# A change to a kernel

A Trainium2 kernel in Tile. Each change is traced through the code before it is run; then its result is given, and at the end why.

## The inputs

From the reference program:

~~~python
kernel_name = 'mk_adaln_d2_jaxref_r8_3e0628'
~~~

The reference program's inputs, by name, type and shape:

~~~text
L0_attn_x: float32 [8, 512, 128]
L0_attn_w: float32 [128]
L0_attn_u: float32 [128]
L0_attn_time_mix_k: float32 [1, 1, 128]
L0_attn_time_mix_v: float32 [1, 1, 128]
L0_attn_time_mix_r: float32 [1, 1, 128]
L0_attn_Wk: float32 [128, 128]
L0_attn_Wv: float32 [128, 128]
L0_attn_Wr: float32 [128, 128]
L0_attn_Wo: float32 [128, 128]
L0_ffn_weight: float32 [128, 128]
L0_ffn_bias: float32 [128]
L0_c: float32 [8, 128]
L0_wmod: float32 [128, 768]
L1_attn_w_cq: float32 [128, 96]
L1_attn_g_qnorm: float32 [96]
L1_attn_w_dq_nope: float32 [96, 512]
L1_attn_w_dq_rope: float32 [96, 1024]
L1_attn_w_ckv: float32 [128, 32]
L1_attn_g_kvnorm: float32 [32]
L1_attn_w_dk_nope: float32 [32, 512]
L1_attn_w_dv: float32 [32, 512]
L1_attn_w_krope: float32 [128, 64]
L1_attn_w_imp: float32 [128, 1]
L1_attn_w_selk: float32 [128, 1536]
L1_attn_w_selv: float32 [128, 512]
L1_attn_w_wink: float32 [128, 1536]
L1_attn_w_winv: float32 [128, 512]
L1_attn_w_gate: float32 [128, 3]
L1_attn_w_proj: float32 [512, 128]
L1_ffn_wf: float32 [128, 128]
L1_ffn_uf: float32 [128, 128]
L1_ffn_bf: float32 [128]
L1_ffn_wi: float32 [128, 128]
L1_ffn_ui: float32 [128, 128]
L1_ffn_bi: float32 [128]
L1_ffn_wc: float32 [128, 128]
L1_ffn_uc: float32 [128, 128]
L1_ffn_bc: float32 [128]
L1_ffn_wo: float32 [128, 128]
L1_ffn_uo: float32 [128, 128]
L1_ffn_bo: float32 [128]
L1_ffn_in_c: float32 [128]
L1_c: float32 [8, 128]
L1_wmod: float32 [128, 768]
~~~

## The kernel

This version passes the check below. Parts that the changes do not touch are left out, as marked.

~~~python
# ... lines 1 to 5 stand in the diff
from concourse import mybir
from concourse.masks import make_identity
from concourse._compat import with_exitstack
FP = mybir.dt.float32
U32 = mybir.dt.uint32
AF = mybir.ActivationFunctionType
ALU = mybir.AluOpType
AX = mybir.AxisListType
PSUM = bass.MemoryType.PSUM
B, T, D = 8, 512, 128
NC = T // 128
H, NOPE, ROPE, VD = 16, 32, 64, 32
HD = NOPE + ROPE
HALF = ROPE // 2
HG = 4
NG = H // HG
QL, KVL = 96, 32
KEEP = 32
# ... lines 24 to 29 left out
B_COLS = [("wc", 128), ("woT0", 128), ("wmodb", 256), ("wd", 1536), ("g", 1), ("g4", 1), ("wkr", 64), ("wimp", 1), ("wgate", 3), ("wselk", 1536),
          ("wselv", 512), ("wwink", 1536), ("wwinv", 512), ("wproj", 512),
          ("cos", NC * HALF), ("sin", NC * HALF), ("ranks", KEEP)]
C_COLS = [("wfT", 128), ("ufT", 128), ("wiT", 128), ("uiT", 128), ("wcT", 128), ("ucT", 128), ("woT", 128),
          ("uoT", 128), ("bf", 1), ("bi", 1), ("bc", 1), ("bo", 1), ("inc", 1)]
def _width(cols):
    return sum(n for _, n in cols)
def _views(t, cols):
    out, at = {}, 0
    for name, n in cols:
        out[name] = t[:, at : at + n]
        at += n
    return out
@with_exitstack
def adaln_kernel(ctx: ExitStack, tc: tile.TileContext, x, pa, pb, pc, out):
# ... lines 45 to 51 stand in the diff
    ident = const.tile([128, 128], FP, name="ident")
    wabs = const.tile([QL, H * KVL], FP, name="wabs")
    mask = const.tile([128, T], FP, name="mask")
    wmix = {n: [const.tile([128, 128], FP, name=f"{n}{i}") for i in range(2)] for n in ("wkT", "wvT", "wrT")}
    wn, u, nu = (const.tile([128, 1], FP, name=n) for n in ("wn", "u", "nu"))
    rep = const.tile([128, 128], FP, name="rep")
    wqT = const.tile([128, 128], FP, name="wqT")
# ... lines 59 to 67 stand in the diff
        for _ in range(4):
            V.scalar_tensor_tensor(t, dst, -0.5, dst, ALU.mult, ALU.mult)
            V.tensor_tensor(t, t, v, ALU.mult)
            V.scalar_tensor_tensor(dst, t, 1.5, dst, ALU.add, ALU.mult)
    def ln_norm(dst, b, key):
# ... lines 73 to 93 stand in the diff
        V.tensor_reduce(am, src, AX.X, ALU.max, apply_absolute_value=True)
        sc = small.tile([128, nb], FP, name=f"sc_{key}", tag="sc")
        V.tensor_scalar(sc, am, 1.0 / 7.5, 1e-30, ALU.mult, ALU.max)
        rc = small.tile([128, nb], FP, name=f"rc_{key}", tag="rc")
        V.reciprocal(rc, sc)
        z = tmp("z")
        V.tensor_tensor(z, src, rc.unsqueeze(2).to_broadcast([128, nb, 32]), ALU.mult)
        e = tmp("e")
        V.tensor_scalar(e.bitcast(U32), z.bitcast(U32), 0x7F800000, None, ALU.bitwise_and)
# ... lines 103 to 105 left out
        V.tensor_scalar(m2, e, 1.0, 1.5 * 2.0**20 + 0.125, ALU.max, ALU.mult)
        q1 = tmp("q1")
        V.tensor_tensor(q1, z, m1, ALU.add)
        V.tensor_tensor(q1, q1, m1, ALU.subtract)
        q2 = tmp("q2")
        G.tensor_tensor(q2, z, m2, ALU.add)
        G.tensor_tensor(q2, q2, m2, ALU.subtract)
        V.tensor_tensor(q1, q1, q2, ALU.min)
        V.tensor_tensor(dst, q1, sc.unsqueeze(2).to_broadcast([128, nb, 32]), ALU.mult)
# ... lines 115 to 122 stand in the diff
        make_identity(nc, ident)
        for l in range(2):
            c_in = WA[f"cT{l}"]
            sg = p1.tile([128, B], FP, name=f"sg{l}")
            S.activation(sg, c_in, AF.Tanh, scale=0.5)
            si = sil0 if l == 0 else p1.tile([128, B], FP, name="sil1")
            V.tensor_scalar(sg, sg, 0.5, 0.5, ALU.mult, ALU.add)
            V.tensor_tensor(si, sg, c_in, ALU.mult)
            ps = pp.tile([128, 6, B], FP, name=f"modps{l}", tag="modps")
            for j in range(6):
                PE.matmul(ps[:, j, :], lhsT=WA[f"wmod{l}"][:, j * 128 : (j + 1) * 128], rhs=si, start=True, stop=True)
# ... lines 134 to 154 left out
        mx_quantize(
            wq, WA["fw"].rearrange("p (n k) -> p n k", k=32), 4,
            lambda n: p1.tile([128, 4, 32], FP, name=f"q{n}_w"), "w",
# ... lines 158 to 162 left out
        ps = pp.tile([QL, H * KVL], FP, name="foldp", tag="foldp")
# ... lines 164 to 172 left out
        S.activation(wabs, ps, AF.Copy, scale=gq)
# ... lines 174 to 184 left out
    cosT = WB["cos"].rearrange("p (c f) -> p c f", f=HALF)
    sinT = WB["sin"].rearrange("p (c f) -> p c f", f=HALF)
    wq_n = wd[0:QL, 0:512]
    wq_r = wd[0:QL, 512:1536].rearrange("k (h d) -> k h d", d=ROPE)
    wv_1 = wd[QL:128, 0:512]
    ww_n = WB["wwink"][:, 0:512]
    ww_r = WB["wwink"][:, 512:1536].rearrange("k (h d) -> k h d", d=ROPE)
    ws_n = WB["wselk"][:, 0:512]
    ws_r = WB["wselk"][:, 512:1536].rearrange("k (h d) -> k h d", d=ROPE)
    wproj = WB["wproj"].rearrange("k (g d) -> k g d", d=D)
    main = ctx.enter_context(ExitStack())
    enter = main.enter_context
# ... lines 197 to 203 stand in the diff
    pi = enter(tc.tile_pool(name="l1i", bufs=1))
    pu = enter(tc.tile_pool(name="l1u", bufs=4))
    ps_s = enter(tc.tile_pool(name="ps_s", bufs=1, space=PSUM))
    ps_t = enter(tc.tile_pool(name="ps_t", bufs=2, space=PSUM))
    ps_o = enter(tc.tile_pool(name="ps_o", bufs=1, space=PSUM))
    ps_p = enter(tc.tile_pool(name="ps_p", bufs=1, space=PSUM))
    def work(i, shape, name):
        return pw.tile(shape, FP, name=name, tag=f"w{i}")
# ... lines 212 to 219 stand in the diff
        G.memset(hT[:, 0:1], 0.0)
# ... lines 221 to 233 stand in the diff
        G.memset(mx[:, 0:1], -1e38)
        V.tensor_tensor_scan(mx[:, 1:], wn.to_broadcast([128, T]), k, -1e38, ALU.add, ALU.max)
        d1 = work(5, [128, T], f"d1_{b}")
        G.tensor_tensor(d1, mx[:, 0:T], mx[:, 1:], ALU.subtract)
        d2 = work(6, [128, T], f"d2_{b}")
        V.tensor_tensor(d2, k, mx[:, 1:], ALU.subtract)
        q = work(0, [128, T], f"q_{b}")
        V.tensor_tensor(q, k, mx[:, 0:T], ALU.subtract)
        S.activation(d1, d1, AF.Exp, bias=wn)
        S.activation(d2, d2, AF.Exp)
        e1 = work(2, [128, T], f"e1_{b}")
        S.activation(e1, q, AF.Relu, bias=u)
        S.activation(e1, e1, AF.Exp, scale=-1.0)
        e2 = q
        S.activation(e2, q, AF.Relu, bias=nu, scale=-1.0)
        S.activation(e2, e2, AF.Exp, scale=-1.0)
# ... lines 250 to 254 left out
        G.memset(bb[:, 0:1], 0.0)
        V.tensor_tensor_scan(aa[:, 1:], d1, ev, 0.0, ALU.mult, ALU.add)
        V.tensor_tensor_scan(bb[:, 1:], d1, d2, 0.0, ALU.mult, ALU.add)
        num = work(8, [128, T], f"num_{b}")
        V.tensor_tensor(num, v, e2, ALU.mult)
        G.tensor_tensor(aa[:, 0:T], aa[:, 0:T], e1, ALU.mult)
        G.tensor_tensor(num, num, aa[:, 0:T], ALU.add)
        den = work(1, [128, T], f"den_{b}")
        V.tensor_tensor(den, bb[:, 0:T], e1, ALU.mult)
        V.tensor_tensor(den, den, e2, ALU.add)
        V.scalar_tensor_tensor(den, er, 1.0, den, ALU.add, ALU.mult)
        for c in range(NC):
# ... lines 267 to 287 stand in the diff
        at = {"z": 2, "e": 3, "m1": 4, "m2": 5, "q1": 6, "q2": 7}
        mx_quantize(
# ... lines 290 to 316 stand in the diff
        G.tensor_tensor(sq, cq, cq, ALU.mult)
        ss = small.tile([128, 2, NC], FP, name=f"ss_{b}", tag="ss")
        for i, (cols, n) in enumerate(((slice(0, QL), QL), (slice(QL, 128), KVL))):
            V.tensor_reduce(ss[:, i, :], sq[:, :, cols], AX.X, ALU.add)
            V.tensor_scalar(ss[:, i, :], ss[:, i, :], 1.0 / n, RMS_EPS, ALU.mult, ALU.add)
        rr = small.tile([128, 2, NC], FP, name=f"rr_{b}", tag="rr")
        rsqrt(rr.rearrange("p k c -> p (k c)"), ss.rearrange("p k c -> p (k c)"), 2 * NC, f"rms{b}")
        V.tensor_tensor(
            cq[:, :, 0:QL], cq[:, :, 0:QL], rr[:, 0, :].unsqueeze(2).to_broadcast([128, NC, QL]), ALU.mult
        )
# ... lines 327 to 350 stand in the diff
        src = s0
        for i in range(KEEP // 8):
            m8 = small.tile([1, 8], FP, name=f"m8_{b}_{i}", tag="m8")
            V.max(m8, src)
            V.match_replace(s1, m8, src, -3.4e38)
            src = s1
        slot = work(5, [1, T], f"slot_{b}")
        V.tensor_tensor(slot, s0, s1, ALU.not_equal)
        ones = work(6, [1, T], f"ones_{b}")
# ... lines 360 to 368 stand in the diff
        V.tensor_tensor(
# ... lines 370 to 389 stand in the diff
        S.activation(h2, tp, AF.Identity, bias=mod1[:, 3, b : b + 1], scale=mod1[:, 4, b : b + 1])
# ... lines 391 to 399 stand in the diff
        f, i, g = gates
        V.scalar_tensor_tensor(f, f, 1.0, cs2, ALU.add, ALU.mult)
        V.scalar_tensor_tensor(i, i, 1.0, g, ALU.add, ALU.mult)
        V.scalar_tensor_tensor(cs2, f, 0.5, i, ALU.mult, ALU.add)
    evac_n = [0]
    def evac(dst, src):
        evac_n[0] += 1
        if evac_n[0] % 2 == 0:
            S.copy(dst, src)
        else:
# ... lines 410 to 542 stand in the diff
        p2 = p1.tile([128, T // 32, KEEP], FP, name=f"p2_{b}_{g}", tag="p2")
        V.transpose(p2.rearrange("p n k -> p (n k)"), sp)
        m2 = pg.tile([128, T // 32], FP, name=f"m2_{b}_{g}", tag="m2")
        V.tensor_reduce(m2, p2, AX.X, ALU.max)
        G.tensor_tensor(p2, p2, m2.unsqueeze(2).to_broadcast([128, T // 32, KEEP]), ALU.subtract)
        S.activation(p2, p2, AF.Exp)
        r2 = pg.tile([128, T // 32], FP, name=f"r2_{b}_{g}", tag="r2")
        V.tensor_reduce(r2, p2, AX.X, ALU.add)
        V.reciprocal(r2, r2)
        G.tensor_tensor(p2, p2, r2.unsqueeze(2).to_broadcast([128, T // 32, KEEP]), ALU.mult)
        pT2 = p1.tile([128, T], FP, name=f"pT2_{b}_{g}", tag="pT2")
        V.transpose(pT2, p2.rearrange("p n k -> p (n k)"))
# ... lines 555 to 561 stand in the diff
        sp = ps_s.tile([128, HG, T], FP, name=f"s_{key}", tag="s")
# ... lines 563 to 573 stand in the diff
        for j in range(HG):
            V.tensor_tensor_reduce(
                out=p[:, j, :], in0=sp[:, j, 0:n], in1=mask[:, T - n :], scale=-1.0, scalar=3.4e38,
                op0=ALU.add, op1=ALU.min, accum_out=nm[:, j : j + 1],
            )
            S.activation(
                p[:, j, :], p[:, j, :], AF.Exp, bias=nm[:, j : j + 1], scale=-1.0, accum_out=rs[:, j : j + 1]
            )
            if j % 2:
                V.reciprocal(rs[:, j - 1 : j + 1], rs[:, j - 1 : j + 1])
                for i in (j - 1, j):
                    G.tensor_scalar(p[:, i, :], p[:, i, :], rs[:, i : i + 1], 1.0, ALU.mult, ALU.mult)
    def weigh(un):
        b, g, a, t = un.b, un.g, un.a, un.t
# ... lines 588 to 685 stand in the diff
        oT = pq.tile([128, T], FP, name=f"oT2_{b}", tag="qA")
# ... lines 687 to 693 stand in the diff
        return np.asarray(a).reshape(128, 1)
    half = ROPE // 2
    freq = (f32(1.0) / (f32(10000.0) ** (np.arange(0, ROPE, 2, dtype=f32) / f32(ROPE)))).astype(f32)
    ang = np.outer(np.arange(T, dtype=f32), freq).astype(f32)
    def table(a):
        return a.astype(f32).reshape(NC, 128, half).transpose(1, 0, 2).reshape(128, NC * half)
    def split(w):
        w = np.asarray(w).reshape(D, H, HD)
        return np.concatenate([w[:, :, :NOPE].reshape(D, H * NOPE), w[:, :, NOPE:].reshape(D, H * ROPE)], axis=1)
    wd = np.zeros((128, 1536), f32)
    wd[:QL, :512] = i["L1_attn_w_dq_nope"]
    wd[:QL, 512:] = i["L1_attn_w_dq_rope"]
# ... lines 706 to 719 left out
    b = {
        "woT0": i["L0_attn_Wo"].T, "wmodb": i["L0_wmod"][:, 384:640], "wc": np.concatenate([i["L1_attn_w_cq"], i["L1_attn_w_ckv"]], axis=1), "wd": wd,
        "g": np.concatenate([i["L1_attn_g_qnorm"], i["L1_attn_g_kvnorm"]]).reshape(128, 1),
        "g4": np.tile(i["L1_attn_g_kvnorm"], HG).reshape(128, 1), "wkr": i["L1_attn_w_krope"], "wimp": i["L1_attn_w_imp"], "wgate": i["L1_attn_w_gate"],
# ... lines 724 to 736 left out
def kernel(**inputs):
    import concourse.bacc as _bacc
    from concourse.bass_utils import run_bass_kernel_spmd as _run
    inputs = {n: np.asarray(v) for n, v in inputs.items()}
# ... lines 741 to 743 left out
    args = [nc.dram_tensor(n, a.shape, mybir.dt.from_np(a.dtype), kind="ExternalInput").ap() for n, a in arrays.items()]
# ... lines 745 to 749 left out
~~~

## The check

Each version is built for the chip and then run in the instruction-level simulator with its race detector on. The run must end, and the outputs must be finite and agree with the reference within bounds. A version can fail by a data race, a semaphore race, a deadlock, NaN or inf, wrong values, a read of memory that it has not written, or a refusal by the build. The simulator fills memory that was never written with NaN and refuses most reads of bytes that still belong to an earlier tile. Tile gives a tile its slot at its first write; tiles of one tag take their slots in the order in which the code first writes them, while other ready work may be reordered; a deadlock over slots is found when the kernel is built.

## Change 1, to the kernel above

~~~diff
--- before.py
+++ after.py
@@ -1,5 +1,5 @@
 import math
-from contextlib import ExitStack
+from contextlib import ExitStack, contextmanager
 import numpy as np
 import concourse.bass as bass
 import concourse.tile as tile
@@ -45,7 +45,6 @@
     nc = tc.nc
     V, S, G, PE = nc.vector, nc.scalar, nc.gpsimd, nc.tensor
     const = ctx.enter_context(tc.tile_pool(name="const", bufs=1))
-    xs = const.tile([128, B, NC, D], FP, name="xs")
     wb = const.tile([128, _width(B_COLS)], FP, name="wb")
     wc = const.tile([128, _width(C_COLS)], FP, name="wc")
     WB, WC = _views(wb, B_COLS), _views(wc, C_COLS)
@@ -59,9 +58,29 @@
     gbias = const.tile([128, B], FP, name="gbias")
     sil0 = const.tile([128, B], FP, name="sil0")
     mod0, mod1 = mods = [const.tile([128, 6, B], FP, name=f"mod{l}") for l in range(2)]
-    h2_dram = ctx.enter_context(tc.tile_pool(name="h2d", bufs=1, space=bass.MemoryType.DRAM))
-    h2_all = [h2_dram.tile([128, T], FP, name=f"h2all{b}") for b in range(B)]
+    dram = ctx.enter_context(tc.tile_pool(name="dram", bufs=1, space=bass.MemoryType.DRAM))
+    h2_all = [dram.tile([128, T], FP, name=f"h2all{b}") for b in range(B)]
+    x1_all = [dram.tile([128, NC, D], FP, name=f"x1all{b}") for b in range(B)]
     small = ctx.enter_context(tc.tile_pool(name="small", bufs=2))
+    pool_x = ctx.enter_context(tc.tile_pool(name="xs", bufs=4))
+    xs = {}
+    def load(b):
+        xs[b] = pool_x.tile([128, NC, D], FP, name=f"x_{b}", tag="x")
+        nc.sync.dma_start(out=xs[b], in_=x[b].rearrange("(c p) d -> p c d", p=128))
+    issued, held = [None], [None]
+    def matmul(*args, **kw):
+        issued[0] = PE.matmul(*args, **kw)
+    def transpose(*args, **kw):
+        issued[0] = PE.transpose(*args, **kw)
+    @contextmanager
+    def in_order(holds=True):
+        if held[0] is None:
+            yield
+        else:
+            with tc.issue_after(held[0].ins):
+                yield
+        if holds:
+            held[0] = issued[0]
     def rsqrt(dst, v, n, key):
         V.tensor_scalar(dst.bitcast(U32), v.bitcast(U32), -0.5, float(0x5F3759DF), ALU.mult, ALU.add)
         t = small.tile([128, n], FP, name=f"rt_{key}", tag=f"rt{n}")
@@ -73,21 +92,21 @@
         st = small.tile([128, NC, 6], FP, name=f"st_{key}", tag="st")
         mv = small.tile([128, NC, 2], FP, name=f"mv_{key}", tag="mv")
         for c in range(NC):
-            V.bn_stats(st[:, c, :], xs[:, b, c, :])
+            V.bn_stats(st[:, c, :], xs[b][:, c, :])
             V.bn_aggr(mv[:, c, :], st[:, c, :])
         ve = small.tile([128, NC], FP, name=f"ve_{key}", tag="ve")
         V.tensor_scalar(ve, mv[:, :, 1], LN_EPS, None, ALU.add)
         rs = small.tile([128, NC], FP, name=f"lrs_{key}", tag="lrs")
         rsqrt(rs, ve, NC, key)
         for c in range(NC):
-            V.tensor_scalar(dst[:, c, :], xs[:, b, c, :], mv[:, c, 0:1], rs[:, c : c + 1], ALU.subtract, ALU.mult)
+            V.tensor_scalar(dst[:, c, :], xs[b][:, c, :], mv[:, c, 0:1], rs[:, c : c + 1], ALU.subtract, ALU.mult)
     def transposed(ps, src):
         for c in range(NC):
-            PE.transpose(ps[:, c * 128 : (c + 1) * 128], src[:, c, :], ident)
+            transpose(ps[:, c * 128 : (c + 1) * 128], src[:, c, :], ident)
     def add_residual(oT, ps, b):
         for c in range(NC):
-            PE.transpose(ps[:, c * 128 : (c + 1) * 128], oT[:, c * 128 : (c + 1) * 128], ident)
-        xb = xs[:, b, :, :].rearrange("p c d -> p (c d)")
+            transpose(ps[:, c * 128 : (c + 1) * 128], oT[:, c * 128 : (c + 1) * 128], ident)
+        xb = xs[b].rearrange("p c d -> p (c d)")
         V.tensor_tensor(xb, ps, xb, ALU.add)
     def mx_quantize(dst, src, nb, tmp, key):
         am = small.tile([128, nb], FP, name=f"am_{key}", tag="am")
@@ -115,8 +134,8 @@
     with tc.tile_pool(name="start", bufs=1) as p1, tc.tile_pool(name="startps", bufs=2, space=PSUM) as pp:
         wa = p1.tile([128, _width(A_COLS)], FP, name="wa")
         nc.scalar.dma_start(out=wa, in_=pa)
-        for b in range(B):
-            nc.sync.dma_start(out=xs[:, b, :, :], in_=x[b].rearrange("(c p) d -> p c d", p=128))
+        for b in range(2):
+            load(b)
         nc.gpsimd.dma_start(out=wb, in_=pb)
         nc.sync.dma_start(out=wc, in_=pc)
         WA = _views(wa, A_COLS)
@@ -197,7 +216,7 @@
     keep = enter(tc.tile_pool(name="keep", bufs=2))
     state = enter(tc.tile_pool(name="state", bufs=1))
     pw = enter(tc.tile_pool(name="work", bufs=1))
-    pb_ = enter(tc.tile_pool(name="l1b", bufs=1))
+    pb_ = enter(tc.tile_pool(name="l1b", bufs=2))
     pg = enter(tc.tile_pool(name="l1g", bufs=2))
     p1 = enter(tc.tile_pool(name="l1s", bufs=1))
     pq = enter(tc.tile_pool(name="l1q", bufs=2))
@@ -212,8 +231,11 @@
     def bank(shape, name):
         return ps_p.tile(shape, FP, name=name, tag="pj")
     def layer0_mix(b):
+        if b + 1 < B and b > 0:
+            load(b + 1)
         xn = work(0, [128, NC, D], f"xn0_{b}")
         ln_norm(xn, b, f"a{b}")
+        yield 0
         tp = bank([128, T], f"tp0_{b}")
         transposed(tp, xn)
         hT = work(1, [128, T + 1], f"h0_{b}")
@@ -221,13 +243,16 @@
         S.activation(hT[:, 1:], tp, AF.Identity, bias=mod0[:, 0, b : b + 1], scale=mod0[:, 1, b : b + 1])
         def mixed(n):
             ps = bank([128, T], f"{n}_{b}")
-            PE.matmul(ps, lhsT=wmix[n][0], rhs=hT[:, 1:], start=True, stop=False)
-            PE.matmul(ps, lhsT=wmix[n][1], rhs=hT[:, 0:T], start=False, stop=True)
+            matmul(ps, lhsT=wmix[n][0], rhs=hT[:, 1:], start=True, stop=False)
+            matmul(ps, lhsT=wmix[n][1], rhs=hT[:, 0:T], start=False, stop=True)
             return ps
+        yield 1
         k = work(2, [128, T], f"k_{b}")
         S.copy(k, mixed("wkT"))
+        yield 0
         v = work(3, [128, T], f"v_{b}")
         S.copy(v, mixed("wvT"))
+        yield 0
         er = work(7, [128, T], f"er_{b}")
         S.activation(er, mixed("wrT"), AF.Exp, scale=-1.0)
         mx = work(4, [128, T + 1], f"mx_{b}")
@@ -267,21 +292,24 @@
             cs = slice(c * 128, (c + 1) * 128)
             V.reciprocal(den[:, cs], den[:, cs])
         V.tensor_tensor(num, num, den, ALU.mult)
+        yield 7
         ops = bank([128, T], f"o0_{b}")
-        PE.matmul(ops, lhsT=WB["woT0"], rhs=num, start=True, stop=True)
+        matmul(ops, lhsT=WB["woT0"], rhs=num, start=True, stop=True)
         oT = work(5, [128, T], f"oT0_{b}")
         S.activation(oT, ops, AF.Copy, scale=mod0[:, 2, b : b + 1])
+        yield 1
         add_residual(oT, bank([128, T], f"rp0_{b}"), b)
     def layer0_linear(b):
-        h = work(0, [128, NC, D], f"hf_{b}")
-        ln_norm(h, b, f"f{b}")
         sbc = small.tile([128, 128], FP, name=f"sbc_{b}", tag="sbc")
         G.tensor_copy(sbc, sil0[:, b : b + 1].to_broadcast([128, 128]))
+        yield 0
         cps = bank([128, 256], f"cbps_{b}")
-        PE.matmul(cps, lhsT=sbc, rhs=WB["wmodb"], start=True, stop=True)
+        matmul(cps, lhsT=sbc, rhs=WB["wmodb"], start=True, stop=True)
         cb = small.tile([128, 256], FP, name=f"cb_{b}", tag="cb")
         S.copy(cb, cps)
         cb = cb.unsqueeze(1)
+        h = work(0, [128, NC, D], f"hf_{b}")
+        ln_norm(h, b, f"f{b}")
         V.scalar_tensor_tensor(h, cb[:, :, 128:256].to_broadcast([128, NC, D]), 1.0, h, ALU.add, ALU.mult)
         G.tensor_tensor(h, h, cb[:, :, 0:128].to_broadcast([128, NC, D]), ALU.add)
         xd = work(1, [128, NC, D], f"xd_{b}")
@@ -290,27 +318,32 @@
             xd.rearrange("p c (n k) -> p (c n) k", k=32), h.rearrange("p c (n k) -> p (c n) k", k=32),
             NC * 4, lambda n: work(at[n], [128, NC * 4, 32], f"{n}_{b}"), f"x{b}",
         )
+        yield 8
         tp = bank([128, T], f"tpf_{b}")
         transposed(tp, xd)
         xdT = work(8, [128, T], f"xdT_{b}")
         S.copy(xdT, tp)
+        yield 1
         ops = bank([128, T], f"of_{b}")
-        PE.matmul(ops, lhsT=wqT, rhs=xdT, start=True, stop=True)
+        matmul(ops, lhsT=wqT, rhs=xdT, start=True, stop=True)
         oT = work(9, [128, T], f"oTf_{b}")
         S.activation(oT, ops, AF.Identity, scale=mod0[:, 5, b : b + 1], bias=gbias[:, b : b + 1])
+        yield 1
         add_residual(oT, bank([128, T], f"rpf_{b}"), b)
     def prepare(b):
         xn = work(0, [128, NC, D], f"xn1_{b}")
         ln_norm(xn, b, f"p{b}")
+        yield 3
         tp = bank([128, T], f"tp1_{b}")
         transposed(tp, xn)
         hT = keep.tile([128, T], FP, name=f"hT1_{b}", tag="hT")
         hsum = small.tile([128, 1], FP, name=f"hsum_{b}", tag="hsum")
         S.activation(hT, tp, AF.Identity, bias=sa[:, b : b + 1], scale=ca[:, b : b + 1])
         V.tensor_reduce(hsum, hT, AX.X, ALU.add)
+        yield 1
         cps = bank([128, NC, 128], f"cps_{b}")
         for c in range(NC):
-            PE.matmul(cps[:, c, :], lhsT=hT[:, c * 128 : (c + 1) * 128], rhs=WB["wc"], start=True, stop=True)
+            matmul(cps[:, c, :], lhsT=hT[:, c * 128 : (c + 1) * 128], rhs=WB["wc"], start=True, stop=True)
         cq = work(1, [128, NC, 128], f"cq_{b}")
         S.copy(cq, cps)
         sq = work(2, [128, NC, 128], f"sq_{b}")
@@ -327,24 +360,9 @@
         G.tensor_tensor(
             cq[:, :, QL:128], cq[:, :, QL:128], rr[:, 1, :].unsqueeze(2).to_broadcast([128, NC, KVL]), ALU.mult
         )
-        tp = bank([128, T], f"tpq_{b}")
-        transposed(tp, cq)
-        nqT = keep.tile([128, T], FP, name=f"nqT_{b}", tag="nqT")
-        S.copy(nqT, tp)
-        hbc = small.tile([128, 128], FP, name=f"hbc_{b}", tag="hbc")
-        G.tensor_copy(hbc, hsum.to_broadcast([128, 128]))
-        gps = bank([128, 3], f"gps_{b}")
-        PE.matmul(gps, lhsT=hbc, rhs=WB["wgate"], start=True, stop=True)
-        gm = small.tile([128, 1], FP, name=f"gm_{b}", tag="gm")
-        V.tensor_reduce(gm, gps, AX.X, ALU.max)
-        gate = keep.tile([128, 3], FP, name=f"gate_{b}", tag="gate")
-        V.tensor_scalar(gate, gps, gm, None, ALU.subtract)
-        S.activation(gate, gate, AF.Exp, scale=1.0 / T)
-        V.tensor_reduce(gm, gate, AX.X, ALU.add)
-        V.reciprocal(gm, gm)
-        V.tensor_scalar(gate, gate, gm, None, ALU.mult)
+        yield 0
         sps = bank([1, T], f"sps_{b}")
-        PE.matmul(sps, lhsT=WB["wimp"], rhs=hT, start=True, stop=True)
+        matmul(sps, lhsT=WB["wimp"], rhs=hT, start=True, stop=True)
         s0 = work(3, [1, T], f"s0_{b}")
         V.tensor_copy(s0, sps)
         s1 = work(4, [1, T], f"s1_{b}")
@@ -360,9 +378,28 @@
         G.memset(ones, 1.0)
         V.tensor_tensor_scan(s1, ones, slot, 0.0, ALU.mult, ALU.add)
         V.tensor_tensor(slot, slot, s1, ALU.mult)
+        yield 0
+        hbc = small.tile([128, 128], FP, name=f"hbc_{b}", tag="hbc")
+        G.tensor_copy(hbc, hsum.to_broadcast([128, 128]))
+        gps = bank([128, 3], f"gps_{b}")
+        matmul(gps, lhsT=hbc, rhs=WB["wgate"], start=True, stop=True)
+        gm = small.tile([128, 1], FP, name=f"gm_{b}", tag="gm")
+        V.tensor_reduce(gm, gps, AX.X, ALU.max)
+        gate = keep.tile([128, 3], FP, name=f"gate_{b}", tag="gate")
+        V.tensor_scalar(gate, gps, gm, None, ALU.subtract)
+        S.activation(gate, gate, AF.Exp, scale=1.0 / T)
+        V.tensor_reduce(gm, gate, AX.X, ALU.add)
+        V.reciprocal(gm, gm)
+        V.tensor_scalar(gate, gate, gm, None, ALU.mult)
+        yield 1
+        tp = bank([128, T], f"tpq_{b}")
+        transposed(tp, cq)
+        nqT = keep.tile([128, T], FP, name=f"nqT_{b}", tag="nqT")
+        S.copy(nqT, tp)
+        yield 2
         slps = bank([128, NC], f"slps_{b}")
         for c in range(NC):
-            PE.transpose(slps[:, c : c + 1], slot[:, c * 128 : (c + 1) * 128], ident[0:1, 0:1])
+            transpose(slps[:, c : c + 1], slot[:, c * 128 : (c + 1) * 128], ident[0:1, 0:1])
         slT = small.tile([128, NC], FP, name=f"slT_{b}", tag="slT")
         V.tensor_copy(slT, slps)
         oh = work(7, [128, NC, KEEP], f"oh_{b}")
@@ -370,20 +407,22 @@
             oh, slT.unsqueeze(2).to_broadcast([128, NC, KEEP]),
             WB["ranks"].unsqueeze(1).to_broadcast([128, NC, KEEP]), ALU.is_equal,
         )
+        yield 1
         ps = bank([128, KEEP], f"selps_{b}")
         for c in range(NC):
-            PE.matmul(ps, lhsT=xn[:, c, :], rhs=oh[:, c, :], start=(c == 0), stop=(c == NC - 1))
+            matmul(ps, lhsT=xn[:, c, :], rhs=oh[:, c, :], start=(c == 0), stop=(c == NC - 1))
         sel = keep.tile([128, 4, KEEP], FP, name=f"sel_{b}", tag="sel")
         S.activation(
             sel, ps.unsqueeze(1).to_broadcast([128, 4, KEEP]), AF.Identity,
             bias=sa[:, b : b + 1], scale=ca[:, b : b + 1],
         )
-        return hT, nqT, gate, sel
+        made_of[b] = hT, nqT, gate, sel
     cs2 = state.tile([128, T], FP, name="cs2")
     V.tensor_scalar(cs2, WC["inc"].to_broadcast([128, T]), 2.0, None, ALU.mult)
     def recur(b):
         xn = work(0, [128, NC, D], f"xnf_{b}")
         ln_norm(xn, b, f"r{b}")
+        yield 3
         tp = bank([128, T], f"tp2_{b}")
         transposed(tp, xn)
         h2 = state.tile([128, T], FP, name=f"h2_{b}", tag="h2")
@@ -391,9 +430,10 @@
         nc.sync.dma_start(out=h2_all[b], in_=h2)
         gates = []
         for i, (w, un, bias, sc) in enumerate((("wfT", "ufT", "bf", 0.5), ("wiT", "uiT", "bi", 0.5), ("wcT", "ucT", "bc", 1.0))):
+            yield i == 0
             ps = bank([128, T], f"{w}_{b}")
-            PE.matmul(ps, lhsT=WC[w], rhs=h2, start=True, stop=False)
-            PE.matmul(ps, lhsT=WC[un], rhs=cs2, start=False, stop=True)
+            matmul(ps, lhsT=WC[w], rhs=h2, start=True, stop=False)
+            matmul(ps, lhsT=WC[un], rhs=cs2, start=False, stop=True)
             r = work(1 + i, [128, T], f"g{w}_{b}")
             S.activation(r, ps, AF.Tanh, bias=WC[bias], scale=sc)
             gates.append(r)
@@ -410,133 +450,158 @@
             V.tensor_copy(dst, src)
     def plain(pool, name, b, g, src, w):
         ps = bank([128, T], f"{name}p_{b}_{g}")
-        PE.matmul(ps, lhsT=w[:, g * 128 : (g + 1) * 128], rhs=src, start=True, stop=True)
+        matmul(ps, lhsT=w[:, g * 128 : (g + 1) * 128], rhs=src, start=True, stop=True)
         dst = pool.tile([128, T], FP, name=f"{name}_{b}_{g}", tag=name)
         S.copy(dst, ps)
         return dst
-    def turned(tok, psums, shape, co, si, key):
-        t = []
-        for i in range(2):
-            ps = psums(i)
-            for k, tab in enumerate((co, si)):
-                r = p1.tile(shape, FP, name=f"rt{2 * i + k}_{key}", tag=f"rt{2 * i + k}")
-                V.tensor_tensor(r, ps, tab, ALU.mult)
-                t.append(r)
-        G.tensor_tensor(tok[0], t[0], t[3], ALU.subtract)
-        G.tensor_tensor(tok[1], t[1], t[2], ALU.add)
-    def rotary(pool, name, b, g, src, w):
+    def turn(t, ps, shape, tabs, key):
+        for tab in tabs:
+            r = p1.tile(shape, FP, name=f"rt{len(t)}_{key}", tag=f"rt{len(t)}")
+            V.tensor_tensor(r, ps, tab, ALU.mult)
+            t.append(r)
+    def turned(t, lo, hi):
+        G.tensor_tensor(lo, t[0], t[3], ALU.subtract)
+        G.tensor_tensor(hi, t[1], t[2], ALU.add)
+    def rotary_tokens(name, b, g, src, w):
         tok = p1.tile([128, NC, HG, ROPE], FP, name=f"{name}k_{b}_{g}", tag="tok")
         hs = slice(g * HG, (g + 1) * HG)
         shape = [128, NC, HG, HALF]
-        def half(i):
+        tabs = [tab.unsqueeze(2).to_broadcast(shape) for tab in (cosT, sinT)]
+        t = []
+        for i in range(2):
             ps = bank(shape, f"{name}m{i}_{b}_{g}")
             for c in range(NC):
-                PE.matmul(
+                matmul(
                     ps[:, c, :, :], lhsT=src[:, c * 128 : (c + 1) * 128],
                     rhs=w[:, hs, i * HALF : (i + 1) * HALF], start=True, stop=True,
                 )
-            return ps
-        turned(
-            (tok[:, :, :, 0:HALF], tok[:, :, :, HALF:]), half, shape, cosT.unsqueeze(2).to_broadcast(shape),
-            sinT.unsqueeze(2).to_broadcast(shape), f"{name}_{b}_{g}",
-        )
+            turn(t, ps, shape, tabs, f"{name}_{b}_{g}")
+            if i == 1:
+                turned(t, tok[:, :, :, 0:HALF], tok[:, :, :, HALF:])
+            yield
+        tok_of[name] = tok
+    def rotary_transposed(pool, name, b, g):
+        tok = tok_of[name]
         dst = pool.tile([128, 2, T], FP, name=f"{name}_{b}_{g}", tag=name)
         for i in range(2):
             ps = bank([128, NC, 128], f"{name}p_{b}_{g}_{i}")
             for c in range(NC):
-                PE.transpose(ps[:, c, :], tok[:, c, 2 * i : 2 * i + 2, :].rearrange("p j d -> p (j d)"), ident)
+                transpose(ps[:, c, :], tok[:, c, 2 * i : 2 * i + 2, :].rearrange("p j d -> p (j d)"), ident)
             evac(dst[:, i, :], ps.rearrange("p c t -> p (c t)"))
-        return dst
-    def batch_keys(b, made):
-        hT, nqT, gate, sel = made
-        krope = p1.tile([128, NC, 2, ROPE], FP, name=f"krope_{b}", tag="krope")
-        shape = [128, NC, HALF]
-        def half(i):
-            ps = bank(shape, f"kr{i}_{b}")
-            for c in range(NC):
-                PE.matmul(
-                    ps[:, c, :], lhsT=hT[:, c * 128 : (c + 1) * 128], rhs=WB["wkr"][:, i * HALF : (i + 1) * HALF],
-                    start=True, stop=True,
-                )
-            raw = p1.tile(shape, FP, name=f"kraw{i}_{b}", tag=f"kraw{i}")
-            S.activation(raw, ps, AF.Copy, scale=1.0 / H)
-            return raw
-        turned((krope[:, :, 0, 0:HALF], krope[:, :, 0, HALF:]), half, shape, cosT, sinT, f"kr_{b}")
-        G.tensor_copy(krope[:, :, 1, :], krope[:, :, 0, :])
-        k1R = pb_.tile([128, T], FP, name=f"k1R_{b}", tag="k1R")
-        ps = bank([128, NC, 128], f"k1p_{b}")
-        for c in range(NC):
-            PE.transpose(ps[:, c, :], krope[:, c, :, :].rearrange("p i d -> p (i d)"), ident)
-        S.copy(k1R, ps.rearrange("p c t -> p (c t)"))
-        k1N = pb_.tile([128, T], FP, name=f"k1N_{b}", tag="k1N")
-        ps = bank([128, T], f"k1l_{b}")
-        PE.matmul(ps, lhsT=rep[QL:128, :], rhs=nqT[QL:128, :], start=True, stop=True)
-        S.activation(k1N, ps, AF.Copy, scale=WB["g4"])
-        stok = p1.tile([KEEP, H, ROPE], FP, name=f"stok_{b}", tag="tok")
-        shape2 = [KEEP, H, HALF]
-        def half2(i):
-            ps = bank(shape2, f"sk{i}_{b}")
-            PE.matmul(ps, lhsT=sel[:, 0, :], rhs=ws_r[:, :, i * HALF : (i + 1) * HALF], start=True, stop=True)
-            return ps
-        turned(
-            (stok[:, :, 0:HALF], stok[:, :, HALF:]), half2, shape2, cosT[0:KEEP, 0:1, :].to_broadcast(shape2),
-            sinT[0:KEEP, 0:1, :].to_broadcast(shape2), f"sk_{b}",
-        )
-        sR = pb_.tile([128, H // 2, 2, KEEP], FP, name=f"sR_{b}", tag="sR")
-        G.memset(sR, 0.0)
-        ps = bank([128, H // 2, KEEP], f"sRp_{b}")
-        for h in range(H // 2):
-            PE.transpose(
-                ps[:, h, :], stok[:, 2 * h : 2 * h + 2, :].rearrange("p j d -> p (j d)"), ident[0:KEEP, 0:KEEP]
-            )
-        for i in range(2):
-            S.copy(sR[64 * i : 64 * (i + 1), :, i, :], ps[64 * i : 64 * (i + 1), :, :])
-        sN = pb_.tile([128, NG, HG, KEEP], FP, name=f"sN_{b}", tag="sN")
-        G.memset(sN, 0.0)
-        ps = bank([128, NG, KEEP], f"sNp_{b}")
-        for g in range(NG):
-            PE.matmul(ps[:, g, :], lhsT=ws_n[:, g * 128 : (g + 1) * 128], rhs=sel[:, 0, :], start=True, stop=True)
-        for j in range(HG):
-            js = slice(32 * j, 32 * (j + 1))
-            S.copy(sN[js, :, j, :], ps[js, :, :])
-        bd = pb_.tile([128, NG, HG, VD], FP, name=f"bd_{b}", tag="bd")
-        G.memset(bd, 0.0)
-        ps = bank([128, NG, HG, VD], f"sv_{b}")
-        PE.matmul(ps, lhsT=sel, rhs=WB["wselv"], start=True, stop=True)
-        for j in range(HG):
-            js = slice(32 * j, 32 * (j + 1))
-            V.tensor_scalar(bd[js, :, j, :], ps[js, :, j, :], gate[js, 1:2], None, ALU.mult)
-        return k1R, k1N, sR, sN, bd
-    def queries(b, g, made):
-        nq = made[1][0:QL, :]
-        return rotary(pq, "qR", b, g, nq, wq_r), plain(pq, "qN", b, g, nq, wq_n), plain(pq, "qA", b, g, nq, wabs)
-    def window(b, g, made):
-        return rotary(p1, "k3R", b, g, made[0], ww_r), plain(p1, "k3N", b, g, made[0], ww_n)
-    def valued(b, g, made):
-        hT, nqT, gate, _ = made
+            yield
+        tok_of[name] = dst
+    def group_inputs(b, g):
+        hT, nqT, gate, _ = made_of[b]
+        nq = nqT[0:QL, :]
+        yield from rotary_tokens("qR", b, g, nq, wq_r)
+        qN = plain(pq, "qN", b, g, nq, wq_n)
+        yield
+        qA = plain(pq, "qA", b, g, nq, wabs)
+        yield
+        yield from rotary_transposed(pq, "qR", b, g)
+        q_of[b, g] = tok_of["qR"], qN, qA
+        need("chosen", b)
+        sel_of[b, g] = chosen(b, g)
+        yield
+        yield from rotary_tokens("k3R", b, g, hT, ww_r)
         vs = []
         for i in range(2):
             ps = bank([128, NC, HG * VD], f"v{i}p_{b}_{g}")
             for c in range(NC):
                 cs = slice(c * 128, (c + 1) * 128)
-                PE.matmul(
+                matmul(
                     ps[:, c, :], lhsT=hT[:, cs] if i else nqT[QL:128, cs],
                     rhs=(WB["wwinv"] if i else wv_1)[:, g * 128 : (g + 1) * 128], start=True, stop=True,
                 )
             vt = pg.tile([128, NC, HG * VD], FP, name=f"v{i}_{b}_{g}", tag=f"v{i}")
             S.activation(vt, ps, AF.Copy, scale=gate[:, 2 * i : 2 * i + 1])
             vs.append(vt)
-        return vs
-    def chosen(b, g, q, keys):
-        qR, qN, _ = q
-        _, _, sR, sN, _ = keys
+            yield
+        v_of[b, g] = vs
+        k3N = plain(p1, "k3N", b, g, hT, ww_n)
+        yield
+        yield from rotary_transposed(p1, "k3R", b, g)
+        k3_of[b, g] = tok_of["k3R"], k3N
+    def chosen_keys(b):
+        _, _, gate, sel = made_of[b]
+        stok = p1.tile([KEEP, H, ROPE], FP, name=f"stok_{b}", tag="stok")
+        shape = [KEEP, H, HALF]
+        tabs = [tab[0:KEEP, 0:1, :].to_broadcast(shape) for tab in (cosT, sinT)]
+        t = []
+        for i in range(2):
+            yield 0
+            ps = bank(shape, f"sk{i}_{b}")
+            matmul(ps, lhsT=sel[:, 0, :], rhs=ws_r[:, :, i * HALF : (i + 1) * HALF], start=True, stop=True)
+            turn(t, ps, shape, tabs, f"sk_{b}")
+        turned(t, stok[:, :, 0:HALF], stok[:, :, HALF:])
+        yield 0
+        sN = pb_.tile([128, NG, HG, KEEP], FP, name=f"sN_{b}", tag="sN")
+        G.memset(sN, 0.0)
+        ps = bank([128, NG, KEEP], f"sNp_{b}")
+        for g in range(NG):
+            matmul(ps[:, g, :], lhsT=ws_n[:, g * 128 : (g + 1) * 128], rhs=sel[:, 0, :], start=True, stop=True)
+        for j in range(HG):
+            js = slice(32 * j, 32 * (j + 1))
+            S.copy(sN[js, :, j, :], ps[js, :, :])
+        yield 0
+        bd = pb_.tile([128, NG, HG, VD], FP, name=f"bd_{b}", tag="bd")
+        G.memset(bd, 0.0)
+        ps = bank([128, NG, HG, VD], f"sv_{b}")
+        matmul(ps, lhsT=sel, rhs=WB["wselv"], start=True, stop=True)
+        for j in range(HG):
+            js = slice(32 * j, 32 * (j + 1))
+            V.tensor_scalar(bd[js, :, j, :], ps[js, :, j, :], gate[js, 1:2], None, ALU.mult)
+        yield 1
+        sR = pb_.tile([128, H // 2, 2, KEEP], FP, name=f"sR_{b}", tag="sR")
+        G.memset(sR, 0.0)
+        ps = bank([128, H // 2, KEEP], f"sRp_{b}")
+        for h in range(H // 2):
+            transpose(
+                ps[:, h, :], stok[:, 2 * h : 2 * h + 2, :].rearrange("p j d -> p (j d)"), ident[0:KEEP, 0:KEEP]
+            )
+        for i in range(2):
+            S.copy(sR[64 * i : 64 * (i + 1), :, i, :], ps[64 * i : 64 * (i + 1), :, :])
+        chosen_of[b] = sR, sN, bd
+    def shared_keys(b):
+        hT, nqT, _, _ = made_of[b]
+        krope = p1.tile([128, NC, 2, ROPE], FP, name=f"krope_{b}", tag="stok")
+        shape = [128, NC, HALF]
+        t = []
+        for i in range(2):
+            yield 0
+            ps = bank(shape, f"kr{i}_{b}")
+            for c in range(NC):
+                matmul(
+                    ps[:, c, :], lhsT=hT[:, c * 128 : (c + 1) * 128], rhs=WB["wkr"][:, i * HALF : (i + 1) * HALF],
+                    start=True, stop=True,
+                )
+            raw = small.tile(shape, FP, name=f"kraw{i}_{b}", tag="kraw")
+            S.activation(raw, ps, AF.Copy, scale=1.0 / H)
+            turn(t, raw, shape, (cosT, sinT), f"kr_{b}")
+        turned(t, krope[:, :, 0, 0:HALF], krope[:, :, 0, HALF:])
+        G.tensor_copy(krope[:, :, 1, :], krope[:, :, 0, :])
+        yield 0
+        k1N = pb_.tile([128, T], FP, name=f"k1N_{b}", tag="k1N")
+        ps = bank([128, T], f"k1l_{b}")
+        matmul(ps, lhsT=rep[QL:128, :], rhs=nqT[QL:128, :], start=True, stop=True)
+        S.activation(k1N, ps, AF.Copy, scale=WB["g4"])
+        yield 2
+        k1R = pb_.tile([128, T], FP, name=f"k1R_{b}", tag="k1R")
+        ps = bank([128, NC, 128], f"k1p_{b}")
+        for c in range(NC):
+            transpose(ps[:, c, :], krope[:, c, :, :].rearrange("p i d -> p (i d)"), ident)
+        S.copy(k1R, ps.rearrange("p c t -> p (c t)"))
+        k1_of[b] = k1R, k1N
+    def chosen(b, g):
+        qR, qN, _ = q_of[b, g]
+        sR, sN, _ = chosen_of[b]
         sp = bank([128, T], f"s2_{b}_{g}")
-        PE.matmul(
+        matmul(
             sp, lhsT=sN[:, g, :, :].rearrange("p j k -> p (j k)"), rhs=qN, start=True, stop=False,
             skip_group_check=True,
         )
         for i in range(2):
-            PE.matmul(
+            matmul(
                 sp[64 * i : 64 * (i + 1), :], lhsT=sR[:, 2 * g + i, :, :].rearrange("p j k -> p (j k)"),
                 rhs=qR[:, i, :], start=False, stop=True, skip_group_check=True,
             )
@@ -555,7 +620,7 @@
         return pT2
     def score(un):
         b, g, a, t = un.b, un.g, un.a, un.t
-        (qR, qN, qA), (k1R, k1N, *_) = q_of[b, g], keys_of[b]
+        (qR, qN, qA), (k1R, k1N) = q_of[b, g], k1_of[b]
         key = f"{b}_{g}_{a}_{t}"
         n = (t + 1) * 128
         qs = slice(t * 128, n)
@@ -563,11 +628,11 @@
         for j in range(HG):
             i, rows = j // 2, slice(64 * (j % 2), 64 * (j % 2 + 1))
             kR = k3_of[b, g][0][rows, i, 0:n] if a else k1R[rows, 0:n]
-            PE.matmul(sp[:, j, 0:n], lhsT=qR[rows, i, qs], rhs=kR, start=True, stop=False)
+            matmul(sp[:, j, 0:n], lhsT=qR[rows, i, qs], rhs=kR, start=True, stop=False)
         for j in range(HG):
             js = slice(32 * j, 32 * (j + 1))
             qn, k = (qN, k3_of[b, g][1]) if a else (qA, k1N)
-            un.scored = PE.matmul(sp[:, j, 0:n], lhsT=qn[js, qs], rhs=k[js, 0:n], start=False, stop=True)
+            matmul(sp[:, j, 0:n], lhsT=qn[js, qs], rhs=k[js, 0:n], start=False, stop=True)
         nm = pu.tile([128, HG], FP, name=f"nm_{key}", tag="nm")
         rs = pu.tile([128, HG], FP, name=f"rs_{key}", tag="rs")
         p = un.p = pi.tile([128, HG, n], FP, name=f"p_{key}", tag=f"p{t}")
@@ -588,98 +653,151 @@
         half, key = t // 2, f"{b}_{g}_{a}_{t}"
         if (b, g, a, half) not in pT_of:
             pT_of[b, g, a, half] = pi.tile(
-                [128, HG, 4 * (half + 1), 128], FP, name=f"pT_{key}", tag=f"pT{half}"
+                [128, HG, 4 * half + 3, 128], FP, name=f"pT_{key}", tag=f"pT{half}"
             )
         pT = pT_of[b, g, a, half]
-        m = NC // (t + 1)
-        m = 2 if m == 2 else m if t == 0 else 1
+        m = {0: 4, 1: 2}.get(t, 1)
         for j in range(0, HG, m):
             tp = ps_t.tile([128, m, t + 1, 128], FP, name=f"t_{key}_{j}", tag="t")
             for i in range(m):
                 for c in range(t + 1):
-                    un.last = PE.transpose(tp[:, i, c, :], un.p[:, j + i, c * 128 : (c + 1) * 128], ident)
-            evac(pT[:, j : j + m, t % 2 : t % 2 + 2 * t + 1 : 2, :], tp)
+                    transpose(tp[:, i, t - c, :], un.p[:, j + i, c * 128 : (c + 1) * 128], ident)
+            evac(pT[:, j : j + m, 1 - t % 2 : 2 * t + 2 - t % 2 : 2, :], tp)
+            yield
     def values(b, g, a, half):
         pT, out_ps, v = pT_of.pop((b, g, a, half)), out_of[b, g], v_of[b, g][a]
         for c in range(2 * half + 2):
-            odd = c == 2 * half + 1
+            odd, at = c == 2 * half + 1, 2 * (2 * half - c) + 1
             for j in range(HG):
                 js = slice(j * VD, (j + 1) * VD)
-                PE.matmul(
+                matmul(
                     out_ps[js, (2 * half + odd) * 128 : (2 * half + 2) * 128], lhsT=v[:, c, js],
-                    rhs=pT[:, j, 2 * c + odd : 2 * c + 2, :], start=False, stop=False, skip_group_check=True,
+                    rhs=pT[:, j, at + odd : at + 2, :], start=False, stop=False, skip_group_check=True,
                 )
     def project(b):
         ops = ps_o.tile([128, T], FP, name=f"op_{b}", tag="o")
         for g in range(NG):
-            PE.matmul(ops, lhsT=wproj[:, g, :], rhs=acc_of[b][:, g, :], start=(g == 0), stop=(g == NG - 1))
+            matmul(ops, lhsT=wproj[:, g, :], rhs=acc_of[b][:, g, :], start=(g == 0), stop=(g == NG - 1))
         oT = p1.tile([128, T], FP, name=f"oT1_{b}", tag="p2")
         S.activation(oT, ops, AF.Copy, scale=mod1[:, 2, b : b + 1])
+        yield
         add_residual(oT, ps_t.tile([128, T], FP, name=f"rp1_{b}", tag="t"), b)
+        ready.add(("attended", b))
+        if b + 1 < B:
+            nc.sync.dma_start(out=x1_all[b], in_=xs[b])
     class Unit:
         def __init__(self, b, g, a, t):
             self.b, self.g, self.a, self.t = b, g, a, t
-    made_of, keys_of, q_of, k3_of, v_of, sel_of, out_of, acc_of, pT_of = ({} for _ in range(9))
+    made_of, k1_of, chosen_of, q_of, k3_of, v_of, sel_of, out_of, acc_of, pT_of, tok_of = ({} for _ in range(11))
     units = [Unit(b, g, a, t) for b in range(B) for g in range(NG) for a in range(2) for t in (3, 0, 2, 1)]
     PER = 8
-    def queries_of(b, g):
-        q_of[b, g] = queries(b, g, made_of[b])
-        sel_of[b, g] = chosen(b, g, q_of[b, g], keys_of[b])
-    def keys_and_values_of(b, g):
-        k3_of[b, g] = window(b, g, made_of[b])
-        v_of[b, g] = valued(b, g, made_of[b])
-    layer0_mix(0)
-    layer0_linear(0)
-    made_of[0] = prepare(0)
-    keys_of[0] = batch_keys(0, made_of[0])
-    queries_of(0, 0)
-    keys_and_values_of(0, 0)
-    for i in range(-2, len(units)):
+    ready = set()
+    def outside():
+        for b in range(B + 2):
+            if b < B:
+                for name, stage in (
+                    ("mixed", layer0_mix), ("linear", layer0_linear), ("made", prepare), ("chosen", chosen_keys),
+                    ("shared", shared_keys),
+                ):
+                    if name == "made":
+                        while b > 1 and ("attended", b - 2) not in ready:
+                            yield 0
+                    yield from stage(b)
+                    ready.add((name, b))
+            if b > 1:
+                while ("attended", b - 2) not in ready:
+                    yield 0
+                yield from recur(b - 2)
+                ready.add(("recur", b - 2))
+    stages, rest = outside(), [0]
+    def advance():
+        if rest[0] > 0:
+            rest[0] -= 1
+            return
+        with in_order(False):
+            rest[0] = next(stages, 1 << 30)
+    def need(name, b):
+        while (name, b) not in ready:
+            rest[0] = 0
+            advance()
+    def inputs():
+        for b in range(B):
+            for g in range(NG):
+                if g == 0:
+                    need("made", b)
+                yield from group_inputs(b, g)
+    feed = inputs()
+    def fed():
+        with in_order():
+            next(feed, None)
+    def output(b, g):
+        if g == 0:
+            acc_of[b] = p1.tile([128, NG, T], FP, name=f"accT_{b}", tag="accT")
+        evac(acc_of[b][:, g, :], out_of.pop((b, g)))
+    while (0, 0) not in k3_of:
+        next(feed)
+    need("shared", 0)
+    next(feed)
+    late = []
+    projecting = None
+    for i in range(-2, len(units) + 3):
         if i + 2 < len(units):
-            score(units[i + 2])
+            un = units[i + 2]
+            if un.g == 0:
+                need("shared", un.b)
+            with in_order():
+                score(un)
         if i < 0:
+            continue
+        for due in late:
+            with in_order():
+                due()
+        late = []
+        if projecting:
+            with in_order():
+                next(projecting, None)
+        if i >= len(units):
+            if projecting is None and i == len(units):
+                projecting = project(B - 1)
             continue
         un = units[i]
         b, g, at = un.b, un.g, i % PER
-        if at == 0:
+        if at == 1 and g == 0 and b > 0:
+            projecting = project(b - 1)
+            with in_order():
+                next(projecting)
+        elif at == 2:
+            projecting = None
             out_of[b, g] = ps_o.tile([128, T], FP, name=f"o_{b}_{g}", tag="o")
-            PE.matmul(
-                out_of[b, g], lhsT=keys_of[b][4][:, g, :, :].rearrange("p j d -> p (j d)"), rhs=sel_of[b, g],
-                start=True, stop=False, skip_group_check=True,
-            )
-        with tc.issue_after(units[min(i + 2, len(units) - 1)].scored.ins):
-            weigh(un)
+            with in_order():
+                matmul(
+                    out_of[b, g], lhsT=chosen_of[b][2][:, g, :, :].rearrange("p j d -> p (j d)"),
+                    rhs=sel_of[b, g], start=True, stop=False, skip_group_check=True,
+                )
+        if at < PER - 1:
+            fed()
+        pieces = weigh(un)
+        for k in range(4):
+            with in_order():
+                next(pieces, None)
+            if k % 2:
+                advance()
+            if k == 1 and at < PER - 1:
+                fed()
+        if at == PER - 1:
+            advance()
+            advance()
         if at % 4 >= 2:
-            with tc.issue_after(un.last.ins):
-                values(b, g, un.a, 1 if at % 4 == 2 else 0)
-        nb, ng = (b, g + 1) if g + 1 < NG else (b + 1, 0)
-        if at == 2 and g == NG - 1 and b + 1 < B:
-            keys_of[b + 1] = batch_keys(b + 1, made_of[b + 1])
-        if at == 3 and nb < B:
-            queries_of(nb, ng)
-        if at == 5 and nb < B:
-            keys_and_values_of(nb, ng)
-        if at == 6:
-            if g == NG - 1:
-                if b > 0:
-                    recur(b - 1)
-            elif b + 1 < B:
-                if g == 0:
-                    layer0_mix(b + 1)
-                elif g == 1:
-                    layer0_linear(b + 1)
-                else:
-                    made_of[b + 1] = prepare(b + 1)
+            late.append(lambda b=b, g=g, a=un.a, half=1 if at % 4 == 2 else 0: values(b, g, a, half))
         if at == PER - 1:
-            if g == 0:
-                acc_of[b] = p1.tile([128, NG, T], FP, name=f"accT_{b}", tag="accT")
-            evac(acc_of[b][:, g, :], out_of.pop((b, g)))
-            if g == NG - 1:
-                project(b)
-    recur(B - 1)
+            late.append(lambda b=b, g=g: output(b, g))
+    need("recur", B - 1)
     for b in range(B):
         h2 = pq.tile([128, T], FP, name=f"h2o_{b}", tag="qN")
         nc.sync.dma_start(out=h2, in_=h2_all[b])
+        if b + 1 < B:
+            xs[b] = pool_x.tile([128, NC, D], FP, name=f"x1_{b}", tag="x")
+            nc.sync.dma_start(out=xs[b], in_=x1_all[b])
         ps = ps_t.tile([128, T], FP, name=f"ho_{b}", tag="t")
         PE.matmul(ps, lhsT=WC["woT"], rhs=h2, start=True, stop=False)
         PE.matmul(ps, lhsT=WC["uoT"], rhs=cs2, start=False, stop=True)
@@ -687,7 +805,7 @@
         S.activation(oT, ps, AF.Tanh, bias=WC["bo"])
         V.tensor_scalar(oT, oT, mod1[:, 5, b : b + 1], None, ALU.mult)
         add_residual(oT, ps_s.tile([128, T], FP, name=f"rp2_{b}", tag="s"), b)
-        nc.sync.dma_start(out=out[b].rearrange("(c p) d -> p c d", p=128), in_=xs[:, b, :, :])
+        nc.sync.dma_start(out=out[b].rearrange("(c p) d -> p c d", p=128), in_=xs[b])
 def _packs(i):
     f32 = np.float32
     def col(a):
~~~

### Trace

1. Hunks in order.
 - Imports: adds `contextmanager`.
 - `xs` becomes a pool of 4 slots (tag "x", [128,4,128] fp32), filled by `load(b)`. A DRAM tile `x1_all[b]` is added. `matmul`/`transpose` wrappers record `issued`, and `in_order` wraps `tc.issue_after`.
 - `ln_norm` and `add_residual` index `xs[b]`; `transposed` takes the `transpose` wrapper.
 - The start section loads only x_0 and x_1. `l1b` goes from 1 to 2 bufs.
 - `layer0_mix`, `layer0_linear`, `prepare`, `recur` become generators using tags w0..w9 and the one PSUM bank "pj".
 - `turned` is split into `turn` (tags rt0..rt3 of `p1`) and `turned`. `rotary_tokens`, `rotary_transposed`, `group_inputs`, `chosen_keys`, `shared_keys` are generators.
 - `pT` shapes and indices change in `weigh` and `values`.
 - `project` yields once and stores x1. The driver becomes `outside`, `inputs`, `advance`, `need`, `late`. The tail reloads x1.

2. The x slots. `load(b + 1)` runs in `layer0_mix(b)` for b > 0. x_4 is loaded in mix(3). `outside` traces recur(0) at the end of its b = 2 pass, before mix(3), so the last reader of x_0 precedes the write of x_4. `load(7)` in mix(6) follows recur(3) likewise. In the tail x_7 stays live while x1_0..x1_6 pass through. Slots come from a free pool, so three circulate, each freed by the out DMA of its own trip. No cycle here.

3. `pT` indices. For t=3, `1 - t % 2 : 2 * t + 2 - t % 2 : 2` is 0:7:2, four places 0,2,4,6 of 7; for t=2 it is 1:6:2, places 1,3,5; for t=1 places 0,2 of 3; for t=0 place 1. `tp[:, i, t - c, :]` reverses c, so t=3 chunk c sits at 6-2c and t=2 chunk c at 5-2c. `values` with half=1 has `at` = 5-2c: c=0 reads 5:7, which is t=2 then t=3; c=3 gives at=-1, and `at + odd : at + 2` is 0:1, t=3 chunk 3. Half=0: c=0 reads 1:3, c=1 reads 0:1. All written, columns matching.

4. PSUM banks: ps_s takes 4, ps_t 2, ps_o 1, ps_p 1, total 8. The largest `t_` tile is 4*128 fp32, one bank. `ps_o` order is o_b_3, op_b at at=1 of the next batch, then o_{b+1}_0 at at=2; `add_residual` for op_b goes to ps_t. `output(b,3)` runs at at=0. Each tile's readers are traced before the next write.

5. Can two generators hold tiles of one single-slot tag at once? `turn` allocates `p1.tile(shape, FP, name=f"rt{len(t)}_{key}", tag=f"rt{len(t)}")`, and `p1 = enter(tc.tile_pool(name="l1s", bufs=1))`. Callers are `rotary_tokens`, driven by the feed, and `chosen_keys` and `shared_keys`, driven by the stages. In `rotary_tokens` the yield stands inside the `for i in range(2)` loop: after i=0, rt0 and rt1 are written, while `turned`, which reads them, runs only at i=1, after the yield. So between those two feed steps rt0 and rt1 are live. The start-up decides whether a stage that uses rt is traced in that window.

6. Feed yields in `group_inputs(0,0)`: qR tokens 2, qN 3, qA 4, qR transposed 6, `chosen` 7, k3R tokens 9, the two v tiles 11, k3N 12, k3R transposed 14. `k3_of[b, g] = ...` follows the 14th yield. The loop `while (0, 0) not in k3_of: next(feed)` therefore needs a 15th `next`. That call sets k3_of[0,0], and since `inputs` has no yield between groups and g=1 skips `need("made", b)`, enters `group_inputs(0,1)`. It runs `rotary_tokens("qR",0,1)` for i=0: bank qRm0_0_1, writes rt0_qR_0_1 and rt1_qR_0_1, and yields with `turned` not yet traced.

7. Has `shared_keys(0)` been traced by then? `need("chosen", 0)`, called after the 6th feed yield, steps the stages until ("chosen",0) is added. That same step goes on into `shared_keys(0)`, which only names `krope` and stops at `yield 0` at the head of its i=0 trip, before any rt write. So the driver's next line, `need("shared", 0)`, traces the whole body of `shared_keys(0)` now, inside the window of step 5. The i=1 half of qR_0_1 comes from the following `next(feed)`.

8. Traced order on the rt tags: rt0_qR, rt1_qR, rt0_kr, rt1_kr, rt2_kr, rt3_kr, `turned` for kr, then rt2_qR, rt3_qR, `turned` for qR. With one slot per tag:
 - rt0_kr takes its slot when rt0_qR is released, which needs `G.tensor_tensor(lo, t[0], t[3], ALU.subtract)` of qR.
 - That instruction reads rt3_qR, whose first write comes after rt3_kr's in its tag, so it waits for rt3_kr's release.
 - rt3_kr is released by `turned` of kr, which reads t[0] = rt0_kr, not yet written.
 The cycle is rt0_kr → `turned` qR → rt3_qR → `turned` kr → rt0_kr.

9. Could reordering of ready work escape it? First writes within a tag keep code order, so rt3_qR cannot precede rt3_kr. A release depends on all of a tile's accessors, those traced later included, so rt0_qR cannot be freed early. The bank "pj" closes a second cycle: k1p_0 transposes `krope`, which needs `turned` kr, and qRm1_0_1, which feeds rt2_qR, is a later tile of the same one-slot tag. The kr banks themselves are freed by the copy into `kraw`, so they neither add to nor break this. `in_order` has no part in it, for `held[0]` is still None here.

10. Remaining places, briefly. The "stok" tag is shared by `stok` and `krope`, but `sRp` reads `stok` before `shared_keys` starts, both in one generator. "tok" belongs to the feed alone. Work tags w0..w9 belong to the one stage generator, which runs stage after stage. `made_of`, `chosen_of` and `k1_of` are filled before their first reads by the `need` calls.

11. Weighing: indices, x slots and PSUM order hold. The crossed hold on rt0..rt3 follows from the fixed start-up trace, not from timing, so every schedule meets it, and the build finds slot deadlocks before any value is computed. The forecast is a deadlock at build, around rt0_kr_0 and rt0_qR_0_1.

Verdict before the run: it deadlocks (chance of passing: 4 in 100).

### Result

The version deadlocked.

~~~text
DeadlockException: Deadlock detected!
Tile x_4_5081 (needed by I-5082, InstDMACopy from kernel.py::69) is waiting for a slot of tag 'x' of pool 'xs' (bufs=4); all of that tag's slots are held by x_0_110, x_1_112, x_2_799, x_3_2811.
Tile sN_2_4503 (needed by I-4504, InstMemset from kernel.py::539) is waiting for a slot of tag 'sN' of pool 'l1b' (bufs=2); all of that tag's slots are held by sN_0_652, sN_1_2547.
Tile bd_2_4535 (needed by I-4536, InstMemset from kernel.py::548) is waiting for a slot of tag 'bd' of pool 'l1b' (bufs=2); all of that tag's slots are held by bd_0_663, bd_1_2564.
Tile sR_2_4597 (needed by I-4598, InstMemset from kernel.py::556) is waiting for a slot of tag 'sR' of pool 'l1b' (bufs=2); all of that tag's slots are held by sR_0_671, sR_1_2639.
Tile sbc_3_5620 (needed by I-5621, InstTensorCopy from kernel.py::304) is waiting for a slot of tag 'sbc' of pool 'small' (bufs=2); all of that tag's slots are held by sbc_1_1454, sbc_2_3344.
Tile bb_1_1097 (needed by I-1099, InstMemset from kernel.py::280) is waiting for a slot of tag 'w4' of pool 'work' (bufs=1); all of that tag's slots are held by mx_1_1078.
Tile rt0_kr_0_770 (needed by I-771, InstTensorTensor from kernel.py::460) is waiting for a slot of tag 'rt0' of pool 'l1s' (bufs=1); all of that tag's slots are held by rt0_qR_0_1_759.
Tile rt1_kr_0_772 (needed by I-773, InstTensorTensor from kernel.py::460) is waiting for a slot of tag 'rt1' of pool 'l1s' (bufs=1); all of that tag's slots are held by rt1_qR_0_1_761.
If the tiles on a line above must be live at the same time, raise bufs= for their tag or give some of them another tag.
  line 864, in kernel: with tile.TileContext(nc) as tc:
~~~

## Trying a fix

Step 8 names this cycle: rt0_kr_0_770 and rt1_kr_0_772 wait for the slots held by rt0_qR_0_1_759 and rt1_qR_0_1_761. `chosen_keys` also keeps rt tiles across a yield. Both stages need tags apart from the feed's; the stage-owned work tags supply them without more space.

~~~diff
--- before.py
+++ after.py
@@ -455,7 +455,8 @@
         S.copy(dst, ps)
         return dst
-    def turn(t, ps, shape, tabs, key):
+    def turn(t, ps, shape, tabs, key, staged=True):
         for tab in tabs:
-            r = p1.tile(shape, FP, name=f"rt{len(t)}_{key}", tag=f"rt{len(t)}")
+            n, name = len(t), f"rt{len(t)}_{key}"
+            r = work(1 + n, shape, name) if staged else p1.tile(shape, FP, name=name, tag=f"rt{n}")
             V.tensor_tensor(r, ps, tab, ALU.mult)
             t.append(r)
@@ -476,5 +477,5 @@
                     rhs=w[:, hs, i * HALF : (i + 1) * HALF], start=True, stop=True,
                 )
-            turn(t, ps, shape, tabs, f"{name}_{b}_{g}")
+            turn(t, ps, shape, tabs, f"{name}_{b}_{g}", staged=False)
             if i == 1:
                 turned(t, tok[:, :, :, 0:HALF], tok[:, :, :, HALF:])
~~~

The rt tags now belong to the feed alone, and w1 to w4 to the sequential stages, whose earlier readers are all traced before the new tiles. The largest staged tile takes 2048 bytes per partition, which those tags already hold. The other listed waits look like consequences. The remaining risk is a later crossing, for instance through k3N or the bank, or a race that the deadlock hid; a pass is more likely than not. Chance of passing: 72 in 100.

The patched version passed the check.

The patch cures the fault for the check: the run bears out that the staged tiles fit on w1 to w4 and that nothing else blocks or corrupts this version (it was not run on a chip). All the interleaving stays. In exchange, the staged tiles wait for the earlier tiles of w1 to w4, and later work tiles of those tags wait for `turned`. No other printed place needs the same mend.

## Why change 1 failed

The deciding rule, from the check's text, is that tiles of one tag are first written in the order in which the code writes them. A slot is freed only after all of its tile's readers, so an interleaved tile of the same one-slot tag can close a circle of waits.

The earlier passing kernel had the same one-slot rt tags, but its `turned` made and consumed all four tiles in one call, with no yield.

On a chip. The build stops while the instructions are being ordered, so no program exists and nothing reaches a chip.

The trace in hindsight. The forecast was right. Steps 5 to 8 decided the case and hold. Recounted: 14 feed yields in `group_inputs(0,0)` (2, 3, 4, 6, 7, 9, 11, 12, 14), so the 15th `next` enters group 1. The `pT` places and eight PSUM banks recount correctly too, and step 2's order of x slots fits the passing run. The result settles the doubt in step 9 about reordering: the builder found no way out. Step 9's second cycle through "pj" follows from the traced order but is not named in the message. With the stages off the rt tags, `turned` of kr no longer waits on `turned` of qR, so the patched version lacks that cycle.

To carry over. When straight-line code is split into generators that are interleaved, check for each tag whether a yield falls between a tile's first write and its last reader, and whether another generator writes enough tiles of that tag in the gap to need the held slot; with one slot, one tile is enough. The waits close into a deadlock only when that last reader itself depends, directly, through other tiles or through a fixed order such as that of `tc.issue_after`, on the tile that waits for the slot.
